# A change to a kernel

A Trainium2 kernel in Tile. Each change is traced through the code before it is run; then its result is given, and at the end why.

## The inputs

From the reference program:

~~~python
kernel_name = 'mk_macaron_d2_jaxref_r8_d865b0'
~~~

The reference program's inputs, by name, type and shape:

~~~text
L0_attn_x: float32 [8, 256, 128]
L0_attn_Wq: float32 [128, 128]
L0_attn_Wk: float32 [128, 128]
L0_attn_Wv: float32 [128, 128]
L0_attn_Wo: float32 [128, 128]
L0_attn_Wbeta: float32 [16, 128]
L0_attn_rms_weight: float32 [128]
L0_ffn_gate_w: float32 [8, 128]
L0_ffn_gate_b: float32 [8]
L0_ffn_w1: float32 [8, 128, 512]
L0_ffn_b1: float32 [8, 512]
L0_ffn_w2: float32 [8, 512, 128]
L0_ffn_b2: float32 [8, 128]
L1_attn_w_qkv: float32 [128, 384]
L1_attn_w_out: float32 [128, 128]
L1_attn_b_out: float32 [128]
L1_attn_gamma: float32 [128]
L1_attn_beta: float32 [128]
L1_ffn_Wg: float32 [128, 8]
L1_ffn_W1: float32 [8, 128, 256]
L1_ffn_W2: float32 [8, 256, 128]
~~~

## The kernel

This version passes the check below. Parts that the changes do not touch are left out, as marked.

~~~python
from contextlib import ExitStack
import concourse.bass as bass
import concourse.tile as tile
from concourse.ap import dram_disjoint_views
from concourse import mybir
from concourse.masks import make_identity
from concourse._compat import with_exitstack
F32 = mybir.dt.float32
I32 = mybir.dt.int32
BF16 = mybir.dt.bfloat16
AF = mybir.ActivationFunctionType
ALU = mybir.AluOpType
AX = mybir.AxisListType
PSUM = bass.MemoryType.PSUM
DRAM = bass.MemoryType.DRAM
P = 128
B, S, D = 8, 256, 128
NH, HD = 16, 8
E = 8
SL = P // B
NT = S // SL
TB = 4
NB = NT // TB
BW = TB * P
CT = TB * SL
F0, F1 = 512, 256
CHUNKS = [(0, 3), (3, 4), (7, 4), (11, 3), (14, 2)]
BANKS = {"h": 3, "y": 2, "m": 2, "f": 1, "gates": 1}
CAP = B * S // E
SORTED = {"f0": 9, "f1": 8}
EPS = 1e-5
QSCALE = 1.0 / HD**0.5
LAGS = {"pe": 0.5, "act": 0.3, "dve": 0.2, "pool": 0.2, "sp": 2.5}
class Weave:
    def __init__(self, load, breathe):
        self.table, self.load = None, load
        self.breathe, self.run_of_rows = breathe, 0
        self.free = dict.fromkeys(("pe", "act", "dve", "pool", "sp"), 0.0)
        self.done = {}
        self.now = 0.0
        self.streams, self.at, self.nexts, self.ranks, self.rank = [], [], [], [], 0
    def also(self, engine, us, lag=0.2):
        self.free[engine] = max(self.now, self.free[engine]) + us
        return self.free[engine] + lag
    def mark(self, key, us=None):
        self.done[key] = self.now if us is None else us
    def spawn(self, stream, rank=None):
        self.ranks.append(self.rank if rank is None else rank)
        self.streams.append(stream)
        self.at.append(self.now)
        self.nexts.append(next(stream, None))
    def run(self, streams):
        for rank, s in streams:
            self.spawn(s, rank)
        streams, at, nexts = self.streams, self.at, self.nexts
        while any(n is not None for n in nexts):
            best = None
            for i, n in enumerate(nexts):
                if n is None:
                    continue
                if n[0] in self.free:
# ... lines 62 to 66 left out
                else:
                    continue
                if best is None or (start, -self.ranks[i], at[i]) < best[:3]:
                    best = start, -self.ranks[i], at[i], i
            if best is None:
# ... lines 72 to 95 left out
def kernel_body(ctx: ExitStack, tc: tile.TileContext, a: dict, out: bass.AP):
    nc = tc.nc
    act, dve, pe, pool = nc.scalar, nc.vector, nc.tensor, nc.gpsimd
    const = ctx.enter_context(tc.tile_pool(name="const", bufs=1))
    work = ctx.enter_context(tc.tile_pool(name="work", bufs=2))
    small = ctx.enter_context(tc.tile_pool(name="small", bufs=3))
    psum = {}
    x = const.tile([P, NT, D], F32, name="x")
    first = CHUNKS[0][1]
    nc.sync.dma_start(out=x[:, :first, :], in_=a["x"][:, :first, :])
    def load(name, cols, queue=nc.sync):
        t = const.tile([P, cols], F32, name=f"w_{name}")
        queue.dma_start(out=t, in_=a[name])
        return t
# ... lines 110 to 112 left out
    ident = const.tile([P, P], F32, name="ident")
    make_identity(nc, ident)
    ones = const.tile([P, P], F32, name="ones")
    pool.memset(ones, 1.0)
    mean_col = const.tile([P, 1], F32, name="mean_col")
    pool.memset(mean_col, 1.0 / D)
    minus_half = const.tile([P, 1], F32, name="minus_half")
    pool.memset(minus_half, -0.5)
    rev = const.tile([P, E], F32, name="rev")
    for e in range(E):
        pool.memset(rev[:, e : e + 1], float(E - e))
    earlier = const.tile([P, P], F32, name="earlier")
# ... lines 125 to 128 left out
    row = const.tile([P, 4], I32, name="row")
    pool.iota(row, pattern=[[0, 4]], base=0, channel_multiplier=1)
    col = const.tile([P, 4], I32, name="col")
    pool.iota(col, pattern=[[1, 4]], base=0, channel_multiplier=0)
    part = const.tile([P, 4], F32, name="part")
    x1 = const.tile([P, NT, D], F32, name="x1")
# ... lines 135 to 139 left out
    rows1 = const.tile([P, 7 * D + E], F32, name="w_rows1")
    wq1, wk1, wv1, w_out, b_out, gamma, beta = (rows1[:, i * D : (i + 1) * D] for i in range(7))
    Wg = rows1[:, 7 * D :]
    def slots_of(n, k=2):
        return (k * n * P + E * (P - 1)) // P
    def bank(tag, k, shape, name):
        return psum["pool"].tile(shape, F32, tag=f"{tag}{k % BANKS[tag]}", name=name, bufs=1)
    def bc(t, n):
        return t.unsqueeze(len(t.shape)).to_broadcast([*t.shape, n])
    def bc_mid(t, n):
        return t.unsqueeze(1).to_broadcast([t.shape[0], n, t.shape[1]])
    def woven(dram, moe, pools):
        scan_room = pools.enter_context(ExitStack())
        scan = scan_room.enter_context(tc.tile_pool(name="scan", bufs=2))
        def breathe():
            pool.tensor_tensor(breath, breath, minus_half.to_broadcast([P, 2]), ALU.pow)
        weave = Weave(act.preload_act_table_set, breathe)
        also, mark = weave.also, weave.mark
        sync = nc.sync
        xd = dram.tile([B, S, D], F32, name="xd", tag="xd", bufs=1)
        n_f = F0 // P
        n_c = len(CHUNKS)
        def vec(n):
            return "dve", 0.07 + 0.00105 * n, 0.14
        tile_no = const.tile([P, slots_of(NT)], F32, name="tile_no")
# ... lines 165 to 168 left out
        before = const.tile([E, 2, E], F32, name="before")
# ... lines 170 to 174 left out
        ones16, earlier16 = (const.tile([P, P], BF16, name=name) for name in ("ones16", "earlier16"))
        before16 = const.tile([E, 2, E], BF16, name="before16")
        breath = const.tile([P, 2], F32, name="breath")
# ... lines 178 to 198 left out
        heads_of = const.tile([P, NH], F32, name="heads_of")
# ... lines 200 to 205 left out
        tiny = const.tile([P, 1], F32, name="tiny")
        pool.memset(tiny, 1e-30)
        sooner = const.tile([P, E, E], I32, name="sooner")
# ... lines 209 to 213 left out
        order = const.tile([P, 2], F32, name="order")
        for k in range(2):
            pool.memset(order[:, k : k + 1], float(k))
        centred = const.tile([P, 2, E], F32, name="centred")
        calls = {("in", c): CHUNKS[c] for c in (0, 1)}
        t0 = CHUNKS[2][0]
# ... lines 220 to 223 left out
        unsorted = [key for key in calls if key not in is_sorted]
# ... lines 225 to 234 left out
        SQRT, SILU, EXP, GELU = (f"{f}_and_others" for f in ("sqrt", "silu", "exp", "gelu"))
        def inverse_root(v, eps, n, name, tag, bufs):
            ve = small.tile([P, n], F32, name=f"ve{name}", tag=f"rstd{tag}", bufs=bufs)
            yield vec(n)
            dve.tensor_scalar(ve, v, eps, None, ALU.add)
            yield "pool", 0.4 + 0.17 * n
            rs = small.tile([P, n], F32, name=f"rs{name}", tag=f"rs{tag}", bufs=bufs)
            pool.tensor_tensor(rs, ve, minus_half.to_broadcast([P, n]), ALU.pow)
            return rs
        def statistics(src, n, name, tag, bufs=1):
            mv = small.tile([P, n, 2], F32, name=f"mv{name}", tag=f"mv{n}{tag}", bufs=bufs)
            for i in range(n):
                st = small.tile([P, 6], F32, name=f"st{name}_{i}", tag="st", bufs=4)
# ... lines 248 to 252 left out
            off = small.tile([P, n], F32, name=f"off{name}", tag=f"off{n}{tag}", bufs=bufs)
# ... lines 254 to 256 left out
        def layer_norm(dst, src, n, name, tag, bufs=1):
            rs, off = yield from statistics(src, n, name, tag, bufs)
            yield from normalized(dst, src, n, rs, off)
        def normalized(dst, src, n, rs, off):
            for i in range(n):
                yield "act", 0.28, 0.05
                act.activation(
                    dst[:, i, :], src[:, i, :], AF.Identity, bias=off[:, i : i + 1],
                    scale=rs[:, i : i + 1],
                )
        most = max(*SORTED.values(), *(n for _, n in calls.values()))
        def flat(shape, n, name, tag, dt, bufs, nt=None):
            size = 1
            for m in shape[1:]:
                size *= m
            top = TB if n <= TB else most
            room = size // nt * slots_of(top) if nt and size % nt == 0 else size // n * top
            t = moe.tile([P, room], dt, name=name, tag=f"{tag}{top}", bufs=bufs if top == TB else 1)[:, :size]
            return t if len(shape) == 2 else t.rearrange("p (a b) -> p a b", b=shape[2])
        def first_largest(p, n, mx, oh, own):
# ... lines 277 to 288 left out
            dve.tensor_tensor(oh, rk, bc(m2, E), ALU.is_equal)
        def softmax(lg, n, own):
            mx = own([P, n], "mx")
            yield vec(n * E)
            dve.tensor_reduce(mx, lg, AX.X, ALU.max)
            d = own([P, n, E], "sd")
            yield vec(n * E)
            dve.tensor_tensor(d, lg, bc(mx, E), ALU.subtract)
            yield "act", 0.3, 0.3, EXP
            ex = own([P, n, E], "ex")
            act.activation(ex, d, AF.Exp)
            sm = own([P, n], "sm")
            yield vec(n * E)
            dve.tensor_reduce(sm, ex, AX.X, ALU.add)
            rc = own([P, n], "rc")
            yield vec(8 * n)
            dve.reciprocal(rc, sm)
            p = own([P, n, E], "p")
            yield vec(n * E)
            dve.tensor_tensor(p, ex, bc(rc, E), ALU.mult)
            return p
        def centring(i, w):
            b = yield from acquire("m")
            yield "pe", 0.2
            pg = bank("m", b, [P, E], f"pgm{i}")
            pe.matmul(pg, lhsT=ones, rhs=w, start=True, stop=True)
            yield vec(E)
            dve.scalar_tensor_tensor(centred[:, i], pg, -1.0 / D, w, ALU.mult, ALU.add)
            mark(("free", "m", b))
            mark(("centred", i))
        def logits(xT, w, m, name):
            b = yield from acquire("m")
            yield "pe", 0.2 * m
            pl = bank("m", b, [P, TB, E], f"pl{name}")
            for i in range(m):
                pe.matmul(pl[:, i, :], lhsT=xT[:, i * P : (i + 1) * P], rhs=w, start=True, stop=True)
            return b, pl
        def transposed(src, m, name, tag):
            b = yield from acquire("m")
            yield "pe", 0.15 * m
            pt = bank("m", b, [P, TB, P], f"pt{name}")
            for i in range(m):
                pe.transpose(pt[:, i, :], src[:, i, :], ident)
            yield "act", 0.1 + 0.13 * m
            xT = work.tile([P, BW], F32, name=f"xT{name}", tag=tag)[:, : m * P]
            act.copy(xT, pt[:, :m].rearrange("p a b -> p (a b)"))
            mark(("free", "m", b))
            return xT
        def gates(key):
# ... lines 338 to 340 left out
            c = chosen[key] = {}
            def own(shape, tag, dt=F32):
                return flat(shape, n, f"{tag}{name}", tag, dt, 1)
            def kept(shape, tag):
                return flat(shape, n, f"{tag}{name}", f"{tag}k", F32, 2)
            lg = own([P, n, E], "lg")
            c["xn"] = xn = own([P, n, D], "xn")
            if key in is_sorted:
                def norms():
                    rs, off = yield from statistics(xs, n, name, "g")
                    c["rs"] = rs
                    mark(("statistics", key))
                    yield from normalized(xn, xs, n, rs, off)
                    mark(("normalized", key))
# ... lines 355 to 363 left out
                    dve.tensor_tensor(lg[:, g : g + m, :], pl[:, :m], bc(c["rs"][:, g : g + m], E), ALU.mult)
# ... lines 365 to 376 left out
            for g in range(0, n, TB):
                m = min(TB, n - g)
                big = [
                    moe.tile([P, TB, E, E], F32, name=f"big{name}_{g}_{k}", tag=f"big{k}", bufs=1)[:, :m]
# ... lines 381 to 421 left out
        def turned_gates(key, g, m):
# ... lines 423 to 432 left out
            gT = work.tile([E, BW], F32, name=f"gT{name}_{g}", tag="gT", bufs=1)
# ... lines 434 to 450 left out
        def route(key, then=None, meanwhile=None):
            c = chosen[key]
            n = sizes[key]
            K = c["o"].shape[1]
            name = "r" + "".join(map(str, key))
            nt = slots_of(n, K)
            both = c["both"]
            def own(shape, tag, dt=F32):
                return flat(shape, n, f"{tag}{name}", tag, dt, 1, nt)
            def kept(shape, tag, dt=I32):
                return flat(shape, n, f"{tag}{name}", f"{tag}k", dt, 2, nt)
            b = yield from acquire("m")
# ... lines 463 to 475 left out
            over = moe.tile([E, most], F32, name=f"over{name}", tag="over", bufs=1)[:, :n]
# ... lines 477 to 480 left out
            tiles = moe.tile([E, 1], F32, name=f"tiles{name}", tag="tiles", bufs=1)
            yield vec(n)
            dve.tensor_reduce(tiles, over, AX.X, ALU.add)
            tb = moe.tile([E, P], BF16, name=f"tb{name}", tag="tb", bufs=1)
# ... lines 485 to 492 left out
            sel = moe.tile([P, 2, most, E], F32, name=f"sel{name}", tag="sel", bufs=1)[:, :K, :n, :]
# ... lines 494 to 534 left out
        def dram_rows(i, nt):
            rows = [
                nc.dram_tensor(f"rows_{i}_{k}", [nt * P, D], F32, kind="Internal").ap() for k in range(2)
            ]
            return rows
        def clearing():
            for k, ((rows, _), us) in enumerate(zip(buffers, (15.0, 45.0, 300.0, 340.0))):
                yield "until", us
                n = rows.shape[0] // P
                for r in range(0, n, (NT + E) // 2):
                    m = min(n - r, (NT + E) // 2)
                    yield "sp", 0.4, 2.0
                    sync.dma_start(
                        out=rows[r * P : (r + m) * P].rearrange("(p w) d -> p w d", p=P), in_=x1[:, :m, :]
                    )
                mark(("clear", k))
        buffers = [dram_rows(i, nt) for i, nt in enumerate(rooms)]
        dram_of = {key: buffers[i] for key, i in places.items()}
        WB = 8
        W2 = moe.tile([P, E, F0], F32, name="W2", tag="W2", bufs=1)
# ... lines 555 to 558 left out
        def experts_of(key, t, engine):
            m = min(TB, sorted_tiles[key] - t)
            _, values = nc.values_load_multi_w_load_instructions(
                chosen[key]["te"][0:1, t : t + m], engines=[engine], min_val=0, max_val=E - 1,
                skip_runtime_bounds_check_because="the kernel clamps it",
            )
            return values
        def loading():
            for key in [*calls, *("f0", "f1")]:
# ... lines 568 to 570 left out
                for t in range(sorted_tiles[key] if sort else E):
                    k = len(loaded)
                    if key in calls or t % 2 == 0:
# ... lines 574 to 576 left out
                        room = moe.tile([P, F0 + n_f], F32, name=f"w{k}", tag="w", bufs=WB)
# ... lines 578 to 599 left out
        def take():
            yield "weights", taken[0]
            taken[0] += 1
            return loaded[taken[0] - 1]
        def release():
            mark(("released", released[0]))
            released[0] += 1
        def first(w, f):
            return w[:, f * P : (f + 1) * P]
        def second(e, f):
            if isinstance(e, int):
                return W2[:, e, f * D : (f + 1) * D]
            return W2[:, bass.ds(e, 1), f * D : (f + 1) * D].rearrange("p e d -> p (e d)")
        def second1(e, f):
            cols = slice(F1 + f * D, F1 + (f + 1) * D)
            if isinstance(e, int):
                return l1["W"][:, e, cols]
            return l1["W"][:, bass.ds(e, 1), cols].rearrange("p e d -> p (e d)")
        def bias(w, f):
            return w[:, F0 + f : F0 + f + 1]
        banks = dict.fromkeys(BANKS, 0)
        def claim(tag):
            banks[tag] += 1
            return banks[tag] - 1
        def acquire(tag):
            k = claim(tag)
            if k >= BANKS[tag]:
                yield "free", tag, k - BANKS[tag]
            return k
        def hidden(name):
            return work.tile([P, BW], F32, name=name, tag="h", bufs=2 * F0 // P)
        def emptying(k, us, f, table=None):
            yield "act", us, 0.3, table
            f()
            mark(("free", "h", k))
# ... lines 635 to 661 left out
                        def relu(h=h, ph=ph, w=w, f=f):
                            act.activation(h[:, : n * P], ph[:, : n * P], AF.Relu, bias=bias(w, f))
# ... lines 664 to 692 left out
        XB = 3
        def fetching():
            k = 0
            for key, nt in sorted_tiles.items():
                yield "routed", key
                for t in range(0, nt, TB):
# ... lines 699 to 702 left out
                    xs = moe.tile([P, TB, D], F32, name=f"xs{k}", tag="xs", bufs=XB)
# ... lines 704 to 710 left out
        def experts(key):
# ... lines 712 to 717 left out
            def turn(g):
                if g * TB < nt:
# ... lines 720 to 728 left out
                    xT = moe.tile([P, TB, P], F32, name=f"xT{name}_{g}", tag="xsT", bufs=2)
                    weave.spawn(emptying(k, 0.6, lambda: act.copy(xT[:, :m], pt[:, :m])))
                    turned[g] = xT, k
            def store(k, y, py, t, m):
                yield "act", 0.6
                act.copy(y[:, :m], py[:, :m])
                mark(("free", "y", k))
                yield "sp", 0.4, 3.5
                t0 = t - m + 1
                sync.dma_start(
                    out=ys[t0 * P : (t + 1) * P].rearrange("(q p) d -> p q d", p=P), in_=y[:, :m]
                )
                if t == nt - 1:
                    mark(("computed", key))
            sums = {}
            of = second if key in calls else second1
            def second_of(t, e, h, k):
# ... lines 746 to 756 left out
                if t % TB == TB - 1 or t == nt - 1:
                    m = t % TB + 1
                    y = moe.tile([P, TB, D], F32, name=f"y{name}_{t}", tag="y")
# ... lines 760 to 775 left out
                def relu(h=h, ph=ph, w=w):
                    for f in range(n_f):
                        act.activation(h[:, f, :], ph[:, f, :], AF.Relu, bias=bias(w, f))
                def gelu(h=h, ph=ph):
                    act.activation(h, ph, AF.Gelu)
# ... lines 781 to 789 left out
        YG = 10
        BY_VECTOR = ("in", 1), ("out", n_c - 3), ("out", n_c - 2)
        def combining(key, parts):
# ... lines 793 to 797 left out
            def joined(what, g, m):
# ... lines 799 to 823 left out
                for i in range(m):
                    gates = moe.tile([P, 2, P], F32, name=f"dg{name}_{g}_{i}", tag="dg")
# ... lines 826 to 845 left out
            def back():
                for part in parts:
                    yield from joined(*part)
            weave.spawn(back())
            for j in range(2 * n):
# ... lines 851 to 853 left out
                y = moe.tile([P, D], F32, name=f"yg{name}_{j}", tag="yg", bufs=YG)
# ... lines 855 to 862 left out
        MB = 6
        SOON = 0, 1
        def preparing():
            for c in range(n_c):
                yield "x", ("in", c)
                yield from prepare(c)
        def prepare(c):
# ... lines 870 to 872 left out
            xn = work.tile([P, TB, D], F32, name=f"xn{name}", tag="xn0", bufs=1)
# ... lines 874 to 889 left out
            xT = scan.tile([P, BW], F32, name=f"xT{name}", tag="xTs", bufs=1)
# ... lines 891 to 893 left out
            def by_batch(t):
                return t.rearrange("p b (c s) -> p c b s", s=SL)
            def relayout(i, pp, m, f, free, t):
# ... lines 897 to 901 left out
                sp = scan.tile([m, BW], F32, name=f"sp{name}_{i}", tag=f"sp{i % 2 if i < 3 else i}", bufs=1)
# ... lines 903 to 913 left out
                dt = dram.tile([B, m, ct], F32, name=f"dt{name}_{i}", tag=f"dt{i}_{ct}")
# ... lines 915 to 924 left out
            def project(i, wT, m, f, t):
                k = yield from acquire("h")
                yield "pe", 0.22 * n, 0.05
                pp = bank("h", k, [m, BW], f"pp{name}_{i}")
                pe.matmul(pp[:, :w], lhsT=wT, rhs=xT[:, :w], start=True, stop=True)
                weave.spawn(relayout(i, pp, m, f, ("free", "h", k), t))
            norms_of = {}
            def norm(i, sp):
# ... lines 933 to 935 left out
                sq = scan.tile([P, BW], F32, name=f"sq{name}_{i}", tag="sq", bufs=1)
# ... lines 937 to 948 left out
                dn = dram.tile([B, NH, ct], F32, name=f"dn{name}_{i}", tag=f"dn{i}_{ct}")
# ... lines 950 to 952 left out
                t = small.tile([P, CT], F32, name=f"nr{name}_{i}", tag="nr")[:, :ct]
# ... lines 954 to 956 left out
            def root_of(i, t):
                sq = scan.tile([P, BW], F32, name=f"sq{name}_{i}", tag="sq", bufs=1)
# ... lines 959 to 965 left out
                ss = small.tile([P, CT], F32, name=f"ss{name}_{i}", tag="ss")[:, :ct]
# ... lines 967 to 969 left out
                nr = small.tile([P, CT], F32, name=f"nr{name}_{i}", tag="nr")[:, :ct]
                act.activation(nr, ss, AF.Sqrt, bias=tiny)
                norms_of[i] = nr
            def inverse(i, t):
# ... lines 974 to 979 left out
                ne = small.tile([P, CT], F32, name=f"ne{name}_{i}", tag="ne")[:, :ct]
                yield vec(ct)
                dve.tensor_scalar(ne, nr, 1e-6, None, ALU.add)
                ri = small.tile([P, CT], F32, name=f"ri{name}_{i}", tag="ri")[:, :ct]
# ... lines 984 to 988 left out
            k, v, q = (scan.tile([P, HD, CT], F32, name=f"t{name}_{i}", tag=f"t{i}", bufs=1)[:, :, :ct] for i in range(3))
            bt = scan.tile([P, CT], F32, name=f"bt{name}", tag="bt")[:, :ct]
# ... lines 991 to 1004 left out
            kn = scan.tile([P, CT, HD + 1], F32, name=f"kn{name}", tag="kn")[:, :ct]
# ... lines 1006 to 1009 left out
            kb = scan.tile([P, CT, HD], F32, name=f"kb{name}", tag="kb")[:, :ct]
            half = small.tile([P, CT], F32, name=f"half{name}", tag="half", bufs=2)[:, :ct]
# ... lines 1012 to 1020 left out
        def making_room(c, v):
# ... lines 1022 to 1024 left out
            for i in range(n):
# ... lines 1026 to 1028 left out
                M = scan.tile([P, SL, HD, HD + 1], F32, name=f"M{name}_{i}", tag="M", bufs=MB)
# ... lines 1030 to 1033 left out
        def queries(c, q, inverse):
            n = CHUNKS[c][1]
            inv = yield from inverse(2, q)
            qn = scan.tile([P, CT, HD], F32, name=f"qns{c}", tag="qn")[:, : n * SL]
            yield "pool", 0.2 + 0.3 * n
            pool.tensor_tensor(qn, q.rearrange("p h t -> p t h"), bc(inv, HD), ALU.mult)
            prepared[c, "q"] = qn
            mark(("queries", c))
        def scanning():
            last = None
            for c in range(n_c):
                yield "room", CHUNKS[c][0]
                yield "prepared", c
                last = yield from steps(c, last)
        def steps(c, last):
# ... lines 1049 to 1051 left out
            end = small.tile([P, HD, HD], F32, name=f"end{c}", tag="end", bufs=2)
            def M(t):
                return states[t0 + t // SL][:, t % SL] if t < ct else end
# ... lines 1055 to 1059 left out
            def e_of(t, mk):
                e = small.tile([P, HD], F32, name=f"e{c}_{t}", tag="e")
                dve.tensor_reduce(e, mk, AX.X, ALU.add)
                return e
            def mk_of(t, name):
                mk = small.tile([P, HD, HD + 1], F32, name=f"mk{c}_{name}", tag="mk")
                dve.tensor_tensor(mk, M(t), bc_mid(kn[:, t + 1], HD), ALU.mult)
                return mk
            m0 = small.tile([P, HD, HD], F32, name=f"m0{c}", tag="u")
# ... lines 1069 to 1071 left out
            r = small.tile([P, HD], F32, name=f"r{c}_0", tag="r")
            dve.tensor_tensor(r, m0k, v[:, :, 0], ALU.subtract)
            for t in range(ct):
# ... lines 1075 to 1077 left out
                if more:
                    yield "dve", 0.09, 0.0
                    rk = small.tile([P, HD], F32, name=f"rk{c}_{t}", tag="rk")
                    dot = small.tile([P, 1], F32, name=f"dot{c}_{t}", tag="dot")
# ... lines 1082 to 1085 left out
                u = small.tile([P, HD, HD], F32, name=f"u{c}_{t}", tag="u")
# ... lines 1087 to 1092 left out
                if more:
                    yield "dve", 0.1, 0.05
                    r = small.tile([P, HD], F32, name=f"r{c}_{t + 1}", tag="r")
# ... lines 1096 to 1102 left out
        def finishing():
            for c in range(n_c):
                yield from finish(c)
        def finish(c):
# ... lines 1107 to 1109 left out
            o = scan.tile([P, BW], F32, name=f"o{name}", tag="o", bufs=1)
            o = o[:, : n * P].rearrange("p (d t) -> p d t", d=HD)
            yield "queries", c
            for i in range(n):
# ... lines 1114 to 1116 left out
                M = states.pop(t0 + i)
                ts = slice(i * SL, (i + 1) * SL)
                qm = scan.tile([P, SL, HD, HD], F32, name=f"qm{name}_{i}", tag="qm")
# ... lines 1120 to 1129 left out
            do = dram.tile([P, HD, ct], F32, name=f"do{name}", tag=f"do{ct}")
            sync.dma_start(out=do, in_=o)
            yield "sp", 0.4, 4.2
            ot = scan.tile([P, BW], F32, name=f"ot{name}", tag="ot", bufs=1)
# ... lines 1134 to 1136 left out
            oT = scan.tile([P, TB, B, SL], F32, name=f"oT{name}", tag="oT", bufs=1)
            act.copy(oT[:, :n], ot.rearrange("p b (c s) -> p c b s", s=SL))
            yield "act", 0.2 + 0.13 * n
            o2 = scan.tile([P, TB, B, SL], F32, name=f"o2{name}", tag="o2", bufs=1)
# ... lines 1141 to 1143 left out
            for i in range(n):
# ... lines 1145 to 1147 left out
                )
            ri = yield from inverse_root(pr[:, :n], 1e-6, n, name, f"{n}o", 1)
            yield "pe", 0.23 * n
            pw = bank("f", 0, [P, TB, D], f"pw{name}")
# ... lines 1152 to 1161 left out
        def routing():
            for key in calls:
                if key == ("in", 1):
                    weave.spawn(centring(0, gwT))
                if key == ("in", 1):
                    yield ("constants",)
                if key[0] == "out":
                    yield "finished", key[1]
                    if key[1] > 1:
                        yield "x", ("out", key[1] - 2)
                yield from gates(key)
        def tensor():
            for key in calls:
                yield from experts(key) if key in is_sorted else dense(key)
        def adds():
            for key in calls:
                if key not in is_sorted:
                    yield from adding(key)
        def combines():
            for key in calls:
                if key == ("in", 2):
                    yield from combining(
                        key, [(("in", c), t - t0, n) for c, (t, n) in enumerate(CHUNKS) if c > 1]
                    )
                elif key in is_sorted:
                    yield from combining(key, [(key, 0, calls[key][1])])
        likely = {}
        def liking():
            yield "room", "layer1"
            yield "centred", 1
            yield "sent", 0
            likely["p"] = p0 = x[:, 0].rearrange("p (t e) -> p t e", e=E)
            pd = dram.tile([B, S, E], F32, name="pd", tag="pd", bufs=1)
            for c, (t0, n) in enumerate(CHUNKS):
                yield "x", ("out", c)
                xs, name = x[:, t0 : t0 + n], f"l{c}"
                def own(shape, tag):
                    if tag == "p":
                        return p0[:, t0 : t0 + n]
                    return one([P, NT, *shape[2:]], f"{tag}{name}", f"c{tag}")[:, :n]
                mv = small.tile([P, TB, 2], F32, name=f"mv{name}", tag="mv4h")[:, :n]
                for i in range(n):
                    st = small.tile([P, 6], F32, name=f"st{name}_{i}", tag="st", bufs=4)
                    yield vec(D)
                    dve.bn_stats(st, xs[:, i, :])
                    yield vec(8)
                    dve.bn_aggr(mv[:, i, :], st)
                xT = yield from transposed(xs, n, name, "xTTrue")
                b, pl = yield from logits(xT, centred[:, 1], n, name)
                rs = yield from inverse_root(mv[:, :, 1], EPS, n, name, f"{n}h", 3)
                lg = own([P, n, E], "gate")
                yield vec(n * E)
                dve.tensor_tensor(lg, pl[:, :n], bc(rs, E), ALU.mult)
                mark(("free", "m", b))
                yield from softmax(lg, n, own)
            mark(("likely", 0))
            for b in range(B):
                yield "sp", 0.4, 0
                sync.dma_start(
                    out=pd[b].rearrange("(c s) e -> s c e", s=SL), in_=p0[b * SL : (b + 1) * SL, :, :]
                )
            yield "sp", 0.4, 2.5
            likely["p1"] = p1 = one([P, NT, E], "p1", "cp")
            sync.dma_start(out=p1, in_=pd.rearrange("b (q s) e -> s (b q) e", s=P))
            mark(("likely", 1), weave.now + 2.5)
        def moving():
            yield "until", 200.0
            yield "sp", 0.4, 5.0
            sync.dma_start(out=rows1, in_=a["rows1"])
            for c, (t0, n) in enumerate(CHUNKS):
                yield "x", ("out", c)
                for b in range(B):
# ... lines 1234 to 1239 left out
                for half in range(2):
                    if not t0 < (half + 1) * NT // 2 <= t0 + n:
                        continue
                    yield "sp", 0.4, 2.5
                    sync.dma_start(
                        out=x1.rearrange("p (b q) d -> p q b d", q=2)[:, half],
                        in_=xd[:, half * P : (half + 1) * P, :].rearrange("b s d -> s b d"),
                    )
                    mark(("x1", half), weave.now + 2.5)
        l1 = {}
        def opening():
            yield "finished", n_c - 1
            scan_room.close()
            l1["room"] = pools.enter_context(tc.tile_pool(name="layer1", bufs=2))
            l1["W"] = one([P, E, 2 * F1], "w_W")
            mark(("room", "layer1"))
            for e in range(E):
                yield "sp", 0.4, 1.0
                sync.dma_start(out=l1["W"][:, e, :], in_=a["w1"][e])
            bits = one([P, 10, 7], "bits", dt=I32)
            for rnd in range(10):
                yield "pool", 1.0
# ... lines 1262 to 1266 left out
        def one(shape, name, tag=None, bufs=1, dt=F32):
            return l1["room"].tile(shape, dt, name=name, tag=tag or name, bufs=bufs)
        GROUPS = {
            "f0": [[2 * b + q for b in range(*bs)] for q, bs in ((0, (0, 4)), (0, (4, B)), (1, (0, 3)), (1, (3, 6)), (1, (6, B)))],
            "f1": [list(range(i, i + TB)) for i in range(0, NT, TB)],
        }
        FEW = {"f0": (1, 3, 4), "f1": (2, 3)}
        ALL = {"f0": (0, 2), "f1": (0, 1)}
        def few_of(key):
            return range(NT - SORTED[key], NT)
        def tiles_of(t, g):
            return t[:, g[0] : g[-1] + 1 : g[1] - g[0]]
        def heads(key):
            yield "room", "layer1"
            c = chosen[key] = dict(xT={})
            if key == "f1":
                c["lg"] = one([P, NT, E], f"lg{key}", "lg")
            c["xn"] = moe.tile([P, most * D], F32, name=f"xn{key}", tag=f"xn{most}", bufs=1)[
                :, : SORTED[key] * D
            ].rearrange("p (n d) -> p n d", d=D)
            for k, g in enumerate(GROUPS[key]):
                weave.spawn(head(key, k, g))
            if key == "f1":
                for k in range(len(GROUPS[key])):
                    yield "head", key, k
            yield from choosing(key)
        def head(key, k, g):
            c = chosen[key]
            if key == "f0":
                yield "x1", GROUPS[key][k][0] % 2
            else:
                yield "attended", g[0] // 2
                yield "attended", g[-1] // 2
            size = len(g)
            dense_too = k in ALL[key]
            src = tiles_of(x1, g)
            name = f"{key}{k}"
            if dense_too:
                xn = moe.tile([P, TB * D], F32, name=f"xn{name}", tag=f"xn{TB}", bufs=1)[:, : size * D]
                xn = xn.rearrange("p (n d) -> p n d", d=D)
                m = ALL[key].index(k)
                yield "through", (unsorted[-2:] if key == "f0" else [("f0", 0), ("f0", 2)])[m]
                yield from head_norm(xn, src, c, k, name)
                xT = c["xT"][k] = yield from transposed(xn, size, name, "xTFalse")
                if key == "f1":
                    b, pl = yield from logits(xT, Wg, size, name)
                    yield vec(size * E)
                    dve.tensor_copy(tiles_of(c["lg"], g), pl[:, :size])
                    mark(("free", "m", b))
            elif key == "f0":
                rows = tiles_of(c["xn"], [t - NT + SORTED[key] for t in g])
                weave.spawn(head_norm(rows, src, c, k, name))
            else:
                rows = tiles_of(c["xn"], [t - NT + SORTED[key] for t in g])
                weave.spawn(head_norm(rows, src, c, k, name))
                yield "centred", 1
                xT = yield from transposed(src, size, name, "xTTrue")
                b, pl = yield from logits(xT, centred[:, 1], size, name)
                yield "rs", name
                yield vec(size * E)
                dve.tensor_tensor(tiles_of(c["lg"], g), pl[:, :size], bc(c["rs", k], E), ALU.mult)
                mark(("free", "m", b))
            mark(("head", key, k))
        def head_norm(xn, src, c, k, name):
            m = src.shape[1]
            mv = small.tile([P, TB, 2], F32, name=f"mv{name}", tag="mv4h")[:, :m]
            for i in range(m):
                st = small.tile([P, 6], F32, name=f"st{name}_{i}", tag="st", bufs=4)
                yield vec(D)
                dve.bn_stats(st, src[:, i, :])
                yield vec(8)
                dve.bn_aggr(mv[:, i, :], st)
            rs = c["rs", k] = yield from inverse_root(mv[:, :, 1], EPS, m, name, f"{m}h", 3)
            mark(("rs", name))
            for i in range(m):
                yield vec(D)
                dve.tensor_scalar(
                    xn[:, i, :], src[:, i, :], mv[:, i, 0:1], rs[:, i : i + 1], ALU.subtract, ALU.mult
                )
            mark(("xn", name))
        def choosing(key):
            c = chosen[key]
            after = dict(took="ex", sc="sd", fe="barred", fr="ex")
            def own(shape, tag, dt=F32):
                return one(shape, f"{tag}{key}", f"c{after.get(tag, tag)}", dt=dt)
            yield ("masks",)
# ... lines 1353 to 1358 left out
            thr = small.tile([P, E], F32, name=f"thr{key}", tag="thr")
# ... lines 1360 to 1362 left out
            def many(t, k):
                return t.unsqueeze(2).to_broadcast([P, k, half, E])
            for rnd in range(10):
                cand = small.tile([P, 7, E], F32, name=f"cand{key}_{rnd}", tag="cand")
# ... lines 1367 to 1374 left out
                def sums(h, pc=pc, ge=ge, rnd=rnd):
                    yield "pe", 0.3, 0.25
                    for t in range(h * half, (h + 1) * half):
                        pe.matmul(pc, lhsT=all_ones, rhs=ge[:, :, t], start=t == 0, stop=t == NT - 1)
                    mark(("counted", key, rnd, h))
# ... lines 1380 to 1389 left out
                ok = small.tile([P, 8, E], F32, name=f"ok{key}_{rnd}", tag="ok")
# ... lines 1391 to 1396 left out
                thr = small.tile([P, E], F32, name=f"thr{key}_{rnd}", tag="thr")
# ... lines 1398 to 1428 left out
            yield vec(P)
            dve.tensor_tensor(barred, less, bc(any_, E), ALU.subtract)
            sc = own([P, NT, E], "sc")
            yield vec(P)
            dve.scalar_tensor_tensor(sc, barred, 4.0, p, ALU.mult, ALU.add)
            oh = own([P, NT, E], "oh", BF16)
            yield from first_largest(sc, NT, own([P, NT], "fm"), oh, own)
            o = oh[:, NT - SORTED[key] :, :]
            c.update(both=o, o=o.unsqueeze(1))
            for k in FEW[key]:
                yield "xn", f"{key}{k}"
            mark(("normalized", key))
            def gating():
                gate = own([P, NT, E], "gate")
                yield vec(P)
                dve.scalar_tensor_tensor(gate, oh, 0.5, p, ALU.mult, ALU.mult)
                c["gate"] = gate
                mark(("gate", key))
                mine = own([P, SORTED[key]], "mine")
                yield vec(SORTED[key] * E)
                dve.tensor_reduce(mine, gate[:, NT - SORTED[key] :], AX.X, ALU.add)
                c["mine"] = mine
                mark(("mine", key))
            yield from route(key, meanwhile=gating())
        def everyone(key):
            n_f = F1 // P
            before = None
            yield ("through", unsorted[-1]) if key == "f0" else ("weights of", 4 * B - 1)
            c = chosen[key]
            order = [(k, e) for k in ALL[key] for e in range(E)]
            for n, (k, e) in enumerate(order + [(None, None)]):
                hs = []
                m = len(GROUPS[key][k]) if k is not None else 0
                if e == 0:
                    yield "head", key, k
                if before:
                    yb = yield from acquire("y")
                    py = bank("y", yb, [P, TB, D], f"py{key}_{n}")
                for f in range(n_f):
                    if k is not None:
                        hb = yield from acquire("h")
                        yield "pe", 0.1 + 0.22 * m, 0.2
# ... lines 1471 to 1476 left out
                        def gelu(h=h, ph=ph):
                            act.activation(h, ph, AF.Gelu)
                        weave.spawn(emptying(hb, 0.2 + 0.1 * m, gelu, GELU))
                        hs.append((h, hb))
                    if before:
                        mb = len(GROUPS[key][before[2]])
                        for i in range(f * mb // n_f, (f + 1) * mb // n_f):
                            for b in before[1]:
                                yield "free", "h", b
                            yield "pe", 0.5, 0.2
                            for ff in range(n_f):
                                pe.matmul(
                                    py[:, i, :], lhsT=before[0][ff][:, i * P : (i + 1) * P],
                                    rhs=second1(before[3], ff), start=ff == 0, stop=ff == n_f - 1,
                                )
                if before:
                    weave.spawn(settling(key, py, yb, before[2], before[3], n), 3 if ("gate", key) in weave.done else None)
                if e == E - 1:
                    mark(("through", (key, k)))
                before = [h for h, _ in hs], [b for _, b in hs], k, e
        SHARED = 12
        added = {}
        kept = dict.fromkeys(("f0", "f1"), 0)
        def settling(key, py, yb, k, e, n):
            c = chosen[key]
            m = len(GROUPS[key][k])
            src = py
            waits = ("gate", key) not in weave.done
            if waits:
                i = kept[key]
                kept[key] += 1
                if key == "f1" and i >= E:
                    yield "weighed", 4 * B - 1
                yield "act", 0.2 + 0.1 * m, 0.15
                if i < E:
                    src = W2[:, i, :].rearrange("p (t d) -> p t d", d=D)
                else:
                    src = one([P, TB, D], f"y{key}_{n}", "w", SHARED)
                act.copy(src[:, :m], py[:, :m])
                mark(("free", "y", yb))
            yield "gate", key
            for i, t in enumerate(GROUPS[key][k]):
                yield "dve", 0.28, 0.0
                dve.scalar_tensor_tensor(
                    x1[:, t, :], src[:, i, :], c["gate"][:, t, e : e + 1], x1[:, t, :], ALU.mult, ALU.add
                )
            if not waits:
                mark(("free", "y", yb))
            added[key, k] = added.get((key, k), 0) + 1
# ... lines 1526 to 1528 left out
        def returning(key):
# ... lines 1530 to 1534 left out
            def back():
                for j, t in enumerate(tiles):
                    yield "got", key, j
                    yield "dve", 0.35, 0.0
                    dve.scalar_tensor_tensor(
                        x1[:, t, :], got.pop(j), c["mine"][:, j : j + 1], x1[:, t, :], ALU.mult, ALU.add
                    )
                    mark(("moved", key, t))
            weave.spawn(back())
            for j in range(len(tiles)):
                yield "pool", 1.27, 0, "rows" if key == "f0" else None
                y = moe.tile([P, D], F32, name=f"yg{key}_{j}", tag="yg", bufs=YG)
# ... lines 1547 to 1552 left out
        def storing():
            for b in range(B):
                yield "moved", "f1", 2 * b
                yield "moved", "f1", 2 * b + 1
                yield "sp", 0.4
                sync.dma_start(
                    out=out[b].rearrange("(q s) d -> s q d", s=P), in_=x1[:, 2 * b : 2 * b + 2, :]
                )
        H1 = HD + 1
        SCORE_BANKS = ["h", "m", "h", "f", "h", "m"]
        s_no = [0]
        made, vs, relued = {}, [], {}
        def s_bank(shape, name):
            return (yield from s_banks([(shape, name)]))[0]
        def s_banks(wanted):
            got = []
            for _ in wanted:
                tag = SCORE_BANKS[s_no[0] % len(SCORE_BANKS)]
                s_no[0] += 1
                got.append((tag, claim(tag)))
            for tag, k in got:
                if k >= BANKS[tag]:
                    yield "free", tag, k - BANKS[tag]
            return [
                (bank(tag, k, shape, name), ("free", tag, k)) for (tag, k), (shape, name) in zip(got, wanted)
            ]
# ... lines 1579 to 1670 left out
        def relu_of(n, g, ps, free, w, left):
            if g % 2:
                yield "act", 0.55, 0.1
                act.activation(w, ps, AF.Relu)
            else:
                yield "dve", 0.65, 0.1
                dve.tensor_scalar(w, ps, 0.0, None, ALU.max)
            mark(free, weave.now - 0.6)
            left[0] -= 1
            if not left[0]:
                mark(("weights of", n))
# ... lines 1682 to 1707 left out
        def summing(b, j, pa, yb, sums):
            yield "act", 0.58, 0.15
            act.copy(sums[:, j - 1 : j + 1, :], pa)
            mark(("free", "y", yb))
            if j == 3:
                weave.spawn(attended(b, sums), 3)
        def attended(b, sums):
            xb = made[b][3]
            on = one([P, 2, NH, HD], f"on{b}", "on", 2)
            for qc in range(2):
# ... lines 1718 to 1725 left out
                den = small.tile([P, 4, 4], F32, name=f"den{b}_{qc}", tag="den")
                yield vec(16)
                dve.tensor_scalar(den, pq[:, :, :, HD], 1e-6, None, ALU.add)
                rd = small.tile([P, 4, 4], F32, name=f"rd{b}_{qc}", tag="rd")
# ... lines 1730 to 1754 left out
            if b == B - 1:
                mv = small.tile([P, 2, 2], F32, name=f"mvy{b}", tag="mvl")
                for i in range(2):
                    st = small.tile([P, 6], F32, name=f"sty{b}_{i}", tag="st", bufs=4)
# ... lines 1759 to 1793 left out
    with tc.tile_pool(name="psum", bufs=2, space=PSUM) as psum["pool"], tc.tile_pool(
        name="dram", bufs=2, space=DRAM
    ) as dram, tc.tile_pool(name="moe", bufs=2) as moe, ExitStack() as pools, tc.manual_schedule(
# ... lines 1797 to 1813 left out
    def wide(v):
        return np.broadcast_to(v, (P, v.shape[-1]))
# ... lines 1816 to 1836 left out
def kernel(**inputs):
# ... lines 1838 to 1841 left out
    for name, v in _layout(inputs).items():
        arrays[f"in_{name}_dram"] = v
        args[name] = nc.dram_tensor(
            f"in_{name}_dram", v.shape, mybir.dt.from_np(v.dtype), kind="ExternalInput"
        ).ap()
    out = nc.dram_tensor("out_0_dram", (B, S, D), F32, kind="ExternalOutput").ap()
# ... lines 1848 to 1852 left out
~~~

## The check

Each version is built for the chip and then run in the instruction-level simulator with its race detector on. The run must end, and the outputs must be finite and agree with the reference within bounds. A version can fail by a data race, a semaphore race, a deadlock, NaN or inf, wrong values, a read of memory that it has not written, or a refusal by the build. The simulator fills memory that was never written with NaN and refuses most reads of bytes that still belong to an earlier tile. Tile gives a tile its slot at its first write; tiles of one tag take their slots in the order in which the code first writes them, while other ready work may be reordered; a deadlock over slots is found when the kernel is built. The race detector takes semaphore waits and drains, with what follows from them, as order. Queue order serves between TensorE's matmuls and transposes, except in the row-tile case below; on another engine it does not order a compute instruction's write after an earlier compute instruction's read, whatever the distance. It also counts as data races, when nothing orders them, two engines on one PSUM bank and 32-partition quadrant, reads included; two matmuls from different row tiles of one tiling mode into one bank and quadrant; and two Pool instructions in which different Q7 cores both read or both write the same 16 partitions, the cores being counted from each operand's start partition. A wait on an engine's compute instruction covers its earlier compute instructions. Most reads of SBUF or PSUM bytes last written under another tensor's name are refused, padding included.

## Change 1, to the kernel above

~~~diff
--- before.py
+++ after.py
@@ -27,7 +27,7 @@
 CHUNKS = [(0, 3), (3, 4), (7, 4), (11, 3), (14, 2)]
 BANKS = {"h": 3, "y": 2, "m": 2, "f": 1, "gates": 1}
 CAP = B * S // E
-SORTED = {"f0": 9, "f1": 8}
+SORTED = {"f0": 10, "f1": 8}
 EPS = 1e-5
 QSCALE = 1.0 / HD**0.5
 LAGS = {"pe": 0.5, "act": 0.3, "dve": 0.2, "pool": 0.2, "sp": 2.5}
@@ -1267,11 +1267,11 @@
         def one(shape, name, tag=None, bufs=1, dt=F32):
             return l1["room"].tile(shape, dt, name=name, tag=tag or name, bufs=bufs)
         GROUPS = {
-            "f0": [[2 * b + q for b in range(*bs)] for q, bs in ((0, (0, 4)), (0, (4, B)), (1, (0, 3)), (1, (3, 6)), (1, (6, B)))],
+            "f0": [[2 * b + q for b in range(*bs)] for q in range(2) for bs in ((0, 3), (3, 6), (6, B))],
             "f1": [list(range(i, i + TB)) for i in range(0, NT, TB)],
         }
-        FEW = {"f0": (1, 3, 4), "f1": (2, 3)}
-        ALL = {"f0": (0, 2), "f1": (0, 1)}
+        FEW = {"f0": (1, 2, 4, 5), "f1": (2, 3)}
+        ALL = {"f0": (0, 3), "f1": (0, 1)}
         def few_of(key):
             return range(NT - SORTED[key], NT)
         def tiles_of(t, g):
@@ -1293,7 +1293,7 @@
         def head(key, k, g):
             c = chosen[key]
             if key == "f0":
-                yield "x1", GROUPS[key][k][0] % 2
+                yield "x1", k // 3
             else:
                 yield "attended", g[0] // 2
                 yield "attended", g[-1] // 2
@@ -1305,7 +1305,7 @@
                 xn = moe.tile([P, TB * D], F32, name=f"xn{name}", tag=f"xn{TB}", bufs=1)[:, : size * D]
                 xn = xn.rearrange("p (n d) -> p n d", d=D)
                 m = ALL[key].index(k)
-                yield "through", (unsorted[-2:] if key == "f0" else [("f0", 0), ("f0", 2)])[m]
+                yield "through", (unsorted[-2:] if key == "f0" else [("f0", k0) for k0 in ALL["f0"]])[m]
                 yield from head_norm(xn, src, c, k, name)
                 xT = c["xT"][k] = yield from transposed(xn, size, name, "xTFalse")
                 if key == "f1":
@@ -1455,10 +1455,10 @@
             before = None
             yield ("through", unsorted[-1]) if key == "f0" else ("weights of", 4 * B - 1)
             c = chosen[key]
+            m = len(GROUPS[key][ALL[key][0]])
             order = [(k, e) for k in ALL[key] for e in range(E)]
             for n, (k, e) in enumerate(order + [(None, None)]):
                 hs = []
-                m = len(GROUPS[key][k]) if k is not None else 0
                 if e == 0:
                     yield "head", key, k
                 if before:
@@ -1479,8 +1479,7 @@
                         weave.spawn(emptying(hb, 0.2 + 0.1 * m, gelu, GELU))
                         hs.append((h, hb))
                     if before:
-                        mb = len(GROUPS[key][before[2]])
-                        for i in range(f * mb // n_f, (f + 1) * mb // n_f):
+                        for i in range(f * m // n_f, (f + 1) * m // n_f):
                             for b in before[1]:
                                 yield "free", "h", b
                             yield "pe", 0.5, 0.2
~~~

### Trace

**Step 1. The diff, hunk by hunk.**
- `SORTED["f0"]` goes from 9 to 10: `most`, the `flat` rooms, `few_of`, the route's tile count, the DRAM row buffers.
- `GROUPS["f0"]`, `FEW`, `ALL`: which tiles of x1 are dense or sorted; head names and the `small` tags `{m}h`.
- `head`: the wait on `"x1"` becomes `k // 3`.
- `head`: the `"through"` keys for f1's dense heads come from `ALL["f0"]`.
- `everyone`: one `m` for the whole call; used in `"pe"` costs, in left-out lines 1471-1476 and in the second product.
- `everyone`: `mb` is replaced by `m`.

**Step 2. Do the groups still partition the sixteen tiles?** The comprehension runs q = 0, then 1.
- k0: 0, 2, 4. k1: 6, 8, 10. k2: 12, 14.
- k3: 1, 3, 5. k4: 7, 9, 11. k5: 13, 15.

`ALL` = (0, 3) gives 0 to 5, six tiles. `FEW` = (1, 2, 4, 5) gives 6 to 15, ten tiles. `few_of` is `range(16 - 10, 16)`, the same ten. Tile 6, formerly dense, is now sorted and in no dense group. Nothing is added twice or dropped.

The rows of `c["xn"]` are indexed by `t - NT + SORTED[key]`: tile 6 gives 0, tile 15 gives 9. With `tiles_of`, k1 is 0:5:2, k2 6:9:2, k4 1:6:2, k5 7:10:2. All ten rows are written, inside a view of `10 * D` columns.

**Step 3. The x1 wait.** Half 0 holds even tiles (`p (b q) d -> p q b d`). k // 3 is 0 for k0 to k2 and 1 for k3 to k5, matching the parity of every group. Each group waits for the half it reads; Tile also tracks the DMA into x1.

**Step 4. Are all awaited keys still marked?** f1's dense heads wait on `("through", ("f0", 0))` and `("through", ("f0", 3))`. `everyone` marks `("through", (key, k))` at e = 7 for k in `ALL[key]`, so 0 and 3 are both marked. `choosing` waits for `"xn"` under f01, f02, f04, f05; each comes from a `head_norm` spawned by the `elif key == "f0"` branch and ending in `mark(("xn", name))`. Matched.

**Step 5. `everyone` with one m.** For f0 m = 3, and both dense groups have three tiles; for f1 m = 4, and both have four. So the former per-group value equals the new one everywhere. On the last trip k is None, but m is now 3 instead of 0; there it feeds only the `before` branch, since the first product is guarded by `if k is not None`.

The second product: f = 0 gives i in range(0, 1), f = 1 gives range(1, 3). All three slices of `py` are written before `settling` copies `py[:, :m]`, also three. Each slice has `start` at ff = 0 and `stop` at ff = 1 before the next begins. The Trainium skill's PSUM page says `first_mm` clears bits over the bank but not data, so finished slices survive.

**Step 6. Held results in `settling`.** At most 16 products can wait for f0's gate: i = 0 to 7 go to W2, i = 8 to 15 to `one(..., "w", SHARED)`, eight of twelve slots. Three tiles of 128 columns fit the 512 of `W2[:, i, :]`. The copy writes :3 and the later reads use 0 to 2.

**Step 7. Sorted tile count.** In `route`, K = 1 and n = 10: `(1280 + 1016) // 128` = 17; formerly 2168 // 128 = 16. The worst padded total cannot exceed 17 tiles by that formula. Does an odd count break pairing of weights? `t % 2 == 0` now takes a weight room at t = 0 to 16, nine times. f1 has (1024 + 1016) // 128 = 15, odd as well, through the same code, with eight rooms; release lines are left out.

The last group is t = 16, m = 1: `te[0:1, 16:17]`; `store` writes rows 16*128 to 17*128. `clearing` takes 12 then 5 row tiles, from `x1[:, :m]`, within 16. How `rooms` is filled is left out.

**Step 8. `flat` rooms.** `most` was 9 and is 10. For shape [.., n] the room is size // 10 * 10. For a multiple of nt it is size // 17 * slots_of(10) = 27 per 17, at least the size. A size such as 10 * 8 = 80 is not a multiple of 17 and takes the other branch exactly. For nine-tile keys that other branch gives a room of 10/9 of the size, again enough. `heads` uses `xn{most}` with `most * D`, the size and tag `flat` gives a sorted xn, so no second buffer appears. `sel` and `over` are sliced to `:n` ≤ 10.

**Step 9. Space.** xn grows 512 bytes per partition, `sel` 64 (at four bytes), each [P, n, E] F32 tag 32 per slot, each [P, nt] tag a few bytes. The growth is small and the total cannot be formed from what is printed.

**Step 10. Can the extra head deadlock over `small` slots?** `mv4h` has three slots. A fourth `bn_aggr` ahead of the first head's last `tensor_scalar` on VectorE would block the queue. Half 0 now spawns k1 and k2 rather than k1 alone, with `liking`'s mv as a possible third. k0 also waits for `("through", unsorted[-2])`. Half 1 spawns k4 and k5, as many as k3 and k4 before, with k3 behind `unsorted[-1]`. Half 0 depends on out chunk 2, as t0 = 7 < 8 ≤ 11; half 1 on chunk 4. A short norm of three tiles separates them, so four at once is unlikely, though times in left-out streams leave a small doubt.

The `rs3h` tag now serves four f0 groups, three slots. Its writer is Pool and its readers VectorE. k1 ends well before k4, and k0 and k3 start a dense call apart.

**Step 11. Gathering back.** Ten tiles meet `YG` = 10 slots; `combining` uses `range(2 * n)`, more trips than slots, with the same tag. `mine` has ten columns reduced from `gate[:, 6:]`, and `c["mine"][:, j]` reaches j = 9. The columns are aligned with tiles 6 to 15.

**Step 12. Weighing.** No printed line gives wrong values or an unwritten read. Residual risks are unseen SBUF headroom first, then the `mv4h` slots. The riskiest new access is the seventeenth routed tile, closed by `nt = slots_of(n, K)` with `t == nt - 1` handling the one-tile group. The forecast is a pass.

Verdict before the run: it passes the check (chance of passing: 80 in 100).

### Result

The version deadlocked.

~~~text
DeadlockException: Deadlock detected!
Tile mvl0_8121 (needed by I-8131, InstBNStatsAggregate from kernel.py::1208) is waiting for a slot of tag 'mv4h' of pool 'small' (bufs=3); all of that tag's slots are held by mvf00_8057, mvf01_8053, mvf02_8055.
If the tiles on a line above must be live at the same time, raise bufs= for their tag or give some of them another tag.
  line 1847, in kernel: with tile.TileContext(nc) as tc:
~~~

## Trying a fix

The message says that `mvl0`, written by the `bn_aggr` in `liking`, finds all 3 slots of `mv4h` held by `mvf00`, `mvf01` and `mvf02`. `liking` and `heads` both wait for `("room", "layer1")`, so they can start together. Each head keeps its `mv` until its last `tensor_scalar`, which waits for Pool's `rs`. Step 10 named these four tiles but judged their overlap unlikely. The `GROUPS` line set it off: even tiles now form three groups instead of two, so three heads plus `liking` need four slots. A repair can supply a fourth. `liking` treats its chunks in sequence and last reads `mv` in `inverse_root`, so one slot under its own tag serves it and leaves three for the heads.

~~~diff
--- before.py
+++ after.py
@@ -1200,5 +1200,5 @@
                         return p0[:, t0 : t0 + n]
                     return one([P, NT, *shape[2:]], f"{tag}{name}", f"c{tag}")[:, :n]
-                mv = small.tile([P, TB, 2], F32, name=f"mv{name}", tag="mv4h")[:, :n]
+                mv = small.tile([P, TB, 2], F32, name=f"mv{name}", tag="mvlike", bufs=1)[:, :n]
                 for i in range(n):
                     st = small.tile([P, 6], F32, name=f"st{name}_{i}", tag="st", bufs=4)
~~~

Three even heads fill `mv4h`, while `liking` writes its own slot, whose previous reader precedes it in its stream. The price is 32 bytes per partition. The tags `rs3h` and `rstd3h` see `f00`, `f01` and `l0`, exactly three, since `f02` has two tiles and uses `2h`. The risks are a later overlap there, the four slots of `st` with one more stream, and the SBUF total after the larger `most`. A pass is likelier than not. Chance of passing: 72 in 100.

The patched version passed the check.

The run confirms that the build finds an order once `liking` has its own slot, and that the checked outputs hold; the patched version was not run on a chip. The patch cures the fault for the check, adds no order among the heads and gives up no part of the change, at 32 bytes per partition. Raising `mv4h` to `bufs=4` in both `liking` and `head_norm` is another place to mend, untested. The order in which the streams issue rests on left-out lines of `Weave.run`, so the overlap is known from the message and not from the printed code. The try's "exactly three" for `rs3h` and `rstd3h` holds only for the first half: over the whole kernel the printed users are `f00`, `f01`, `f03`, `f04`, `l0` and `l3`, six for three slots.

## Why change 1 failed

The deciding rule is in the check's description: a tile takes its slot at its first write, and a deadlock over slots is found when the kernel is built. The first write here is a `dve.bn_aggr`, and the read that would free a head's slot is a `dve.tensor_scalar` on the same engine. Under `tc.manual_schedule` the write likely stands ahead of every such last read; the message does not name the instruction behind it.

Before the change half 0 had two heads, so with one tile of `liking` the demand was three against three slots.

On a chip. The build stops while the instructions are being ordered, so no program exists and nothing reaches a chip.

The trace in hindsight. Step 10 reached the right tag and the right instruction order: "A fourth `bn_aggr` ahead of the first head's last `tensor_scalar` on VectorE would block the queue." It then discounted k0 because it waits for `("through", unsorted[-2])`, and closed on "four at once is unlikely". That wait does not make k0 start after another user has finished. The count alone does not prove a deadlock, since half 1 already had three heads that could meet `liking` in the passing kernel.

The same step counted the `rs3h` users as "four f0 groups". It left out `liking`, whose `inverse_root` takes `f"{n}h"` and so uses that tag for its three-tile chunks 0 and 3. The patched version leaves those root tags shared and passes.

Step 12 ranked unseen SBUF headroom above the `mv4h` slots; the order should have been reversed.

To carry over. When a change splits work into more concurrently spawned streams, count every user of each shared pool tag against its `bufs`, including streams the diff does not touch, and accept a wait as protection only if it orders one user's last read before another's first write. More users than slots is a risk and not yet a deadlock: a first write may wait for a slot, as long as the accesses that free one neither stand behind that write in the order nor depend on work that does.
